# A change to a kernel

A Trainium2 kernel in Tile. Each change is traced through the code before it is run; then its result is given, and at the end why.

## The inputs

From the reference program:

~~~python
kernel_name = 'mk_gps_d2_gnn_r16_9b443a'
~~~

The reference program's inputs, by name, type and shape:

~~~text
x: float32 [625, 1024]
src: int32 [10000]
dst: int32 [10000]
L0_gnn_rms_w: float32 [1024]
L0_gnn_W_down: float32 [1024, 256]
L0_gnn_Wl: float32 [256, 256]
L0_gnn_Wr: float32 [256, 256]
L0_gnn_att: float32 [4, 64]
L0_gnn_W_up: float32 [256, 1024]
L0_mix_W_q: float32 [1024, 1024]
L0_mix_b_q: float32 [1024]
L0_mix_W_k: float32 [1024, 1024]
L0_mix_b_k: float32 [1024]
L0_mix_W_v: float32 [1024, 1024]
L0_mix_b_v: float32 [1024]
L0_mix_W_o: float32 [1024, 1024]
L0_mix_b_o: float32 [1024]
L0_ffn_w_gate: float32 [256, 1024]
L0_ffn_w_up: float32 [256, 1024]
L0_ffn_w_down: float32 [1024, 256]
L1_gnn_W_self0: float32 [1024, 1024]
L1_gnn_W_neigh0: float32 [1024, 1024]
L1_gnn_b0: float32 [1024]
L1_gnn_W_self1: float32 [1024, 1024]
L1_gnn_W_neigh1: float32 [1024, 1024]
L1_gnn_b1: float32 [1024]
L1_mix_Wq: float32 [1024, 1024]
L1_mix_bq: float32 [1024]
L1_mix_Wk: float32 [1024, 1024]
L1_mix_bk: float32 [1024]
L1_mix_Wv: float32 [1024, 1024]
L1_mix_bv: float32 [1024]
L1_mix_Wo: float32 [1024, 1024]
L1_mix_bo: float32 [1024]
L1_ffn_g1: float32 [1024]
L1_ffn_g2: float32 [1024]
L1_ffn_Wq: float32 [1024, 1024]
L1_ffn_Wkc: float32 [256, 1024]
L1_ffn_Wvc: float32 [256, 1024]
L1_ffn_Wo: float32 [1024, 1024]
L1_ffn_Wr: float32 [8, 1024]
L1_ffn_expert_bias: float32 [8]
L1_ffn_sW1: float32 [1024, 1024]
L1_ffn_sW2: float32 [1024, 1024]
L1_ffn_sW3: float32 [1024, 1024]
L1_ffn_eW1: float32 [8, 1024, 1024]
L1_ffn_eW2: float32 [8, 1024, 1024]
L1_ffn_eW3: float32 [8, 1024, 1024]
~~~

## The kernel

This version passes the check below. Parts that the changes do not touch are left out, as marked.

~~~python
from contextlib import ExitStack
import concourse.bass as bass
import concourse.tile as tile
from concourse import mybir
from concourse.masks import make_identity
from concourse._compat import with_exitstack
FP = mybir.dt.float32
BF = mybir.dt.bfloat16
HF = mybir.dt.float16
FR = mybir.dt.float32r
I32 = mybir.dt.int32
AF = mybir.ActivationFunctionType
ALU = mybir.AluOpType
AX = mybir.AxisListType
PSUM = bass.MemoryType.PSUM
DRAM = bass.MemoryType.DRAM
N = 625
NT = 5
P = 125
NP = 626
# ... lines 21 to 37 left out
def gps_kernel(tc: tile.TileContext, w: dict, out: bass.AP):
# ... lines 39 to 42 left out
def attempt(ctx: ExitStack, tc: tile.TileContext, w: dict, out: bass.AP, shifted: bool):
    nc = tc.nc
    const = ctx.enter_context(tc.tile_pool(name="const", bufs=1))
    dram = ctx.enter_context(tc.tile_pool(name="dram", bufs=1, space=DRAM))
# ... lines 47 to 66 left out
    def test(col, src, n, pool):
        p, f = src.shape
        lo = pool.tile([128, n], FP, tag="lo", name="lo", bufs=1)[0:p, 0:f]
        hi = pool.tile([128, n], FP, tag="hi", name="hi", bufs=1)[0:p, 0:f]
        nc.vector.tensor_scalar(lo, src, LEAST, None, op0=ALU.is_ge)
        nc.vector.tensor_scalar(hi, src, MOST, None, op0=ALU.is_le)
        nc.vector.tensor_tensor(lo, lo, hi, op=ALU.mult)
        nc.vector.tensor_reduce(inside[0:p, col:col + 1], lo, AX.X, ALU.min)
    turn = [0]
    def copy(dst, src):
        turn[0] ^= 1
        if turn[0]:
            nc.vector.tensor_copy(dst, src)
        else:
            nc.scalar.activation(dst, src, AF.Copy)
    def rows(pool, src, lo, n, tag, bufs=2):
        t = pool.tile([128, n], FP, tag=tag, name=tag, bufs=bufs)
        nc.sync.dma_start(out=t, in_=src[:, lo:lo + n].to_broadcast([128, n]))
        return t
    class Half:
        def __init__(self, pool, src, c, tag="w", padded=None):
            v = src.rearrange("(k p) n -> p k n", p=128)
            self.parts = []
            for i in range(2):
                t = pool.tile([128, 4, 512], FP, tag=tag, name="w", padded_shape=padded)
                nc.sync.dma_start(out=t, in_=v[:, 4 * i:4 * i + 4, c * 512:(c + 1) * 512])
                self.parts.append(t)
        def __call__(self, k, lo=0, n=512):
            return self.parts[k // 4][:, k % 4, lo:lo + n]
    def group(dst, pairs):
        for i, (lhsT, rhs) in enumerate(pairs):
            made = nc.tensor.matmul(dst, lhsT=lhsT, rhs=rhs, start=(i == 0), stop=(i == len(pairs) - 1))
        latest["pe"] = made.ins.name
    latest = {}
    def behind(ins, name):
        tc.add_manual_dep(ins.ins, name, mybir.DependencyInfo(mybir.DependencyClass.Sync,
                                                              mybir.DependencyReason.DATA), reason="pace")
        return ins
    def feat(name, pairs):
        p = ps2(name)
        for h in range(2):
            group(p[:, h, :HN], [(a, b[:, h * HN:(h + 1) * HN]) for a, b in pairs])
        return p[:, :, :HN]
    def halves(ap):
        return ap.rearrange("p (h n) -> p h n", h=2)
    def nodes(t):
        return slice(t * P, (t + 1) * P)
    def pad(T):
        nc.vector.memset(T[:, :, N:NP], 0.0)
    def transpose_in(T, t, src, finish=None):
        for h in range(2):
            p = ps1("ptr").rearrange("p (c n) -> p c n", c=4)
            for c in range(4):
                k = 4 * h + c
                nc.tensor.transpose(p[:, c, :P], src[:, k * 128:(k + 1) * 128], ident[:P, :P])
            dst = T[:, 4 * h:4 * h + 4, nodes(t)]
            if finish is None:
                copy(dst, p[:, :, :P])
# ... lines 125 to 132 stand in the diff
    CT = CTr if shifted else CTr.bitcast(FP)
    xrows = w["x"].rearrange("(t p) d -> t p d", p=P)
    class Stream:
        def __init__(self):
            self.open = []
        def __call__(self, prep=None, pe=None, after=None, after2=None):
            if prep is not None:
                prep()
            for steps in self.open:
                if steps:
                    steps.pop(0)()
            self.open = [steps for steps in self.open if steps]
            if pe is not None:
                pe()
            self.open.append([f for f in (after, after2) if f is not None])
        def flush(self):
            while self.open:
                self()
                self.open = [steps for steps in self.open if steps]
    wpool = graph.enter_context(tc.tile_pool(name="w", bufs=6))
    big = graph.enter_context(tc.tile_pool(name="big", bufs=2))
    midp = graph.enter_context(tc.tile_pool(name="mid", bufs=4))
    mixed_up = graph.enter_context(ExitStack())
    mix = mixed_up.enter_context(tc.tile_pool(name="mix", bufs=1))
    hand = graph.enter_context(ExitStack())
    hand.enter_context(tc.manual_schedule(engines={
        mybir.EngineType.PE, mybir.EngineType.DVE, mybir.EngineType.Activation,
        mybir.EngineType.Pool, mybir.EngineType.SP}))
    do = Stream()
    hold = {}
    def mid(shape, name):
        return midp.tile(shape, FP, tag="mid", name=name)
    def bigT(name):
        return big.tile([128, KC, NP], FP, tag="big", name=name, padded_shape=[128, KC, 640])
    class LinearAttention:
# ... lines 168 to 173 left out
        def bias(self, src, c, tag):
            t = mix.tile([128, 512], FP, tag=tag, name=tag, bufs=1)
            self.rows_on.dma_start(out=t, in_=src[:, c * 512:(c + 1) * 512].to_broadcast([128, 512]))
# ... lines 177 to 181 left out
        def half(self, c, loaded=False, biased=False):
# ... lines 183 to 189 left out
            self.kv.append(mix.tile([128, 4, 256], FP, tag="kv", name="kv", bufs=2))
        def key(self, t):
            kf, bk, wk = self.kf, self.bk, self.wk
            def pe():
                hold["pk", t] = ps2("pk")[:, 0, :] if self.large else ps1("pk")
                group(hold["pk", t][:P], [(self.xnT[:, k, nodes(t)], wk(k)) for k in range(KC)])
# ... lines 196 to 207 left out
        def value(self, t):
            v, bv, wv = self.v, self.bv, self.wv
            def pe():
                hold["pv", t] = ps2("pv")[:, 0, :] if self.large else ps1("pv")
                group(hold["pv", t][:P], [(self.xnT[:, k, nodes(t)], wv(k)) for k in range(KC)])
# ... lines 213 to 218 left out
        def states(self):
            kf, v, kv = self.kf, self.v, self.kv[-1]
            raw = mix.tile([128, 4, 129], FP, tag="raw", name="raw", bufs=1)
            def state(a):
                def pe():
                    hold["pkv", a] = ps1("pkv")
                    group(hold["pkv", a][:, :129], [(kf[:, t, a * 128:(a + 1) * 128], v[:, t, a, :])
# ... lines 226 to 228 left out
                def after2():
                    mask = blockmask.unsqueeze(1).to_broadcast([128, 4, 128])
                    nc.vector.tensor_tensor(kv[:, :, 0:128], raw[:, :, 0:128], mask, op=ALU.mult)
                    nc.vector.tensor_tensor(kv[:, :, 128:256], raw[:, :, 128:129].to_broadcast([128, 4, 128]), mask,
                                            op=ALU.mult)
                do(None, pe, after, after2 if a == 3 else None)
                self.work(0.6)
            return [lambda a=a: state(a) for a in range(4)]
        def query(self, m):
            if m % 4 == 0:
                self.wq = Half(wpool, w[self.names[0]], m // 4)
            wq = self.wq
            def pe():
                hold["pq"] = feat("pq", [(wq(k, m % 4 * 128, 128), self.xnT[:, k, :]) for k in range(KC)])
            def after():
                pq = hold["pq"]
                qe = mix.tile([128, NP], FP, tag="qe", name="qe", bufs=1)
                nc.scalar.activation(halves(qe), pq, AF.Exp, bias=self.bq[:, m:m + 1])
                qf = mix.tile([128, NP], FP, tag="qf", name="qf", bufs=2)
                nc.scalar.activation(halves(qf), pq, AF.Relu, bias=self.bq[:, m:m + 1])
                nc.vector.scalar_tensor_tensor(qf, qe, 1.0, qf, op0=ALU.min, op1=ALU.add)
                hold["qf", m] = qf
            do(None, pe, after)
            self.work(8.6)
        def answer(self, m, oT):
            kv, a = self.kv[m // 4], m % 4
            def pe():
                hold["pdo"] = [feat("pd", [(kv[:, a, 128:256], hold["qf", m])]),
                               feat("po", [(kv[:, a, 0:128], hold["qf", m])])]
            def after():
                pd, po = hold["pdo"]
                z = mix.tile([128, NP], FP, tag="qe", name="z", bufs=1)
                nc.vector.tensor_scalar(halves(z), pd, 1e-6, None, op0=ALU.add)
                nc.vector.reciprocal(z, z)
                nc.vector.tensor_tensor(halves(oT[:, m, :]), po, halves(z), op=ALU.mult)
            do(None, pe, after)
            self.work(2.3)
    with ExitStack() as st0:
        main = st0.enter_context(tc.tile_pool(name="l0", bufs=1))
        xl1 = main.tile([P, NT, 4, 65], FP, name="xl1")
# ... lines 269 to 274 stand in the diff
            psums.append((psA.enter_context(tc.tile_pool(name="psA", bufs=1, space=PSUM)), 3))
            xin = big.tile([P, NT, D], FP, tag="big", name="xin")
            rows_dma(nc.sync, xin[:, 0, :], xrows[0])
            si = pool.tile([128, EN], I32, name="si")
            di = pool.tile([128, EN], I32, name="di")
            rw = pool.tile([128, KC], FP, name="rw")
            nc.scalar.dma_start(out=rw, in_=w["rms_w"])
            rows_dma(nc.sync, xin[:, 1, :], xrows[1])
            wd = wpool.tile([128, KC, 256], FP, tag="w", name="wd")
            nc.sync.dma_start(out=wd, in_=w["W_down"].rearrange("(k p) n -> p k n", p=128))
            for t in range(2, NT):
                rows_dma(nc.sync, xin[:, t, :], xrows[t])
            wlr = wpool.tile([128, 2, 512], FP, tag="w", name="wlr")
            nc.sync.dma_start(out=wlr[:, :, 0:256], in_=w["gat_Wl"].rearrange("(k p) n -> p k n", p=128))
            nc.sync.dma_start(out=wlr[:, :, 256:512], in_=w["gat_Wr"].rearrange("(k p) n -> p k n", p=128))
            att = pool.tile([128, 256], FP, name="att")
            def load_edges():
                for dst, name in ((si, "src"), (di, "dst")):
                    flat = w[name].rearrange("a b -> (a b)")
                    nc.scalar.dma_start(out=dst[:, 0:EF], in_=flat[0:128 * EF].rearrange("(p t) -> p t", t=EF))
                    nc.scalar.dma_start(out=dst[0:ER, EF:EN], in_=flat[128 * EF:E].rearrange("(p t) -> p t", t=1))
                nc.scalar.dma_start(out=att, in_=w["att"].to_broadcast([128, 256]))
            places = pool.tile([128, NP], HF, name="places")
            nc.gpsimd.iota(places, pattern=[[1, NP]], base=0, channel_multiplier=0,
                           allow_small_or_imprecise_dtypes=True)
            none = pool.tile([128, 440], FP, name="none")
            nc.gpsimd.memset(none, FAR if shifted else 0.0)
            lin = LinearAttention(xnT, ("L0_Wq", "L0_Wk", "L0_bk", "L0_Wv", "L0_bv"), w["L0_bq"],
# ... lines 303 to 310 stand in the diff
            up = pool.tile([128, EN], FP, name="up")
            dm = pool.tile([128, EN], FP, name="dm")
            at = pool.tile([128, EN], I32, name="at")
            def edge_numbers():
                if not shifted:
                    nc.vector.tensor_scalar(att, att, 0.8, None, op0=ALU.mult)
                for dst, src in ((sf, si), (df, di)):
                    nc.vector.memset(dst[:, EF:EN], -1.0)
                    nc.vector.tensor_copy(dst[:, 0:EF], src[:, 0:EF])
                    nc.vector.tensor_copy(dst[0:ER, EF:EN], src[0:ER, EF:EN])
                nc.vector.tensor_scalar(up, df, float(HN), None, op0=ALU.is_ge)
                nc.vector.scalar_tensor_tensor(dm, up, -float(HN), df, op0=ALU.mult, op1=ALU.add)
                nc.vector.tensor_scalar(up, up, 4095.0, 1.0, op0=ALU.mult, op1=ALU.add)
                row, col = (df, sf) if shifted else (sf, df)
                nc.vector.scalar_tensor_tensor(at, row, float(N), col, op0=ALU.mult, op1=ALU.add)
            pad(xnT)
            nc.vector.memset(xl1[:, :, :, 64:65], 1.0)
            counting = [(lo, hi, t) for lo, hi in (((0, 27), (27, 53), (53, EN)) if shifted else ((0, EN),))
                        for t in range(lo, hi)]
            part = dict(done=0, held=0)
            made_ahead = []
            def one_hot():
                t = part["done"] + len(made_ahead)
                slot = ring[:, t % 10, :]
                od, os = slot[:, 0:HN + 1], slot[:, HN + 1:HN + 1 + NP]
                nc.vector.tensor_scalar(od, places[:, 0:HN + 1], dm[:, t:t + 1], up[:, t:t + 1],
                                        op0=ALU.is_equal, op1=ALU.mult)
                nc.vector.tensor_scalar(os, places, sf[:, t:t + 1], None, op0=ALU.is_equal)
                made_ahead.append((od, os))
            def count():
                if part["held"] or part["done"] == EN:
                    return False
                lo, hi, t = counting[part["done"]]
                part["held"] = 2 * (t == hi - 1)
                def prep():
# ... lines 346 to 349 left out
                def pe():
                    od, os = hold["hot"]
                    if t == lo:
                        part["pc"] = psums[-1][0].tile([128, NT, 512], FP, tag="pct", name="pct", bufs=1)
                    for j in range(NT):
                        made = nc.tensor.matmul(part["pc"][:P, j, :HN], lhsT=os[:, nodes(j)],
                                                rhs=od[:, :HN], start=(t == lo), stop=(t == hi - 1))
                    latest["pe"] = made.ins.name
                def decode():
                    for j in range(0, NT, 2):
# ... lines 360 to 364 left out
                        nc.vector.tensor_scalar(u, v, 1728.0 if shifted else 2047.0, BIG, op0=ALU.subtract, op1=ALU.add)
                        nc.vector.tensor_scalar(u, u, BIG, None, op0=ALU.subtract)
                        if lo == 0:
# ... lines 368 to 373 left out
                    if hi == EN:
                        for s in range(NT):
                            nc.vector.tensor_tensor(CTr[:, s, nodes(s)], CT[:, s, nodes(s)], ident[:P, :P],
                                                    op=ALU.add)
                do(prep, pe, decode if t == hi - 1 else None)
                return True
            xlr = mid([P, NT, 512], "xlr")
            xl_d = dram.tile([N, 256], FP, name="xl_d")
            xr_d = dram.tile([N, 256], FP, name="xr_d")
            mv = pool.tile([P, NT, 2], FP, name="mv")
            rstd = pool.tile([P, NT], FP, name="rstd")
            r0 = pool.tile([P, NT], FP, name="r0")
            def norm(t):
                st = pool.tile([P, 2, 6], FP, tag="st", name="st", bufs=2)
                for h in range(2):
                    nc.vector.bn_stats(st[:, h, :], xin[:, t, h * 512:(h + 1) * 512])
                nc.vector.bn_aggr(mv[:, t, :], st)
                rs = rstd[:, t:t + 1]
                nc.scalar.activation(rs, mv[:, t, 1:2], AF.Sqrt, bias=eps_ln[:P], scale=1.0)
                nc.vector.reciprocal(rs, rs)
                nc.vector.tensor_scalar(xin[:, t, :], xin[:, t, :], mv[:, t, 0:1], rs,
                                        op0=ALU.subtract, op1=ALU.mult)
            def root(t):
                rr, rs = r0[:, t:t + 1], rstd[:, t:t + 1]
                nc.vector.scalar_tensor_tensor(rr, mv[:, t, 1:2], rs, rs, op0=ALU.mult, op1=ALU.mult)
                nc.scalar.activation(rr, rr, AF.Sqrt, bias=eps_6[:P], scale=1.0)
                nc.vector.reciprocal(rr, rr)
            def turn_x(t):
                do(None, lambda: transpose_in(xnT, t, xin[:, t, :]))
            def down(t):
                def pe():
                    pd = hold["pd", t] = ps1("pxd").rearrange("p (c n) -> p c n", c=4)
                    for c in range(2):
                        group(pd[:, c, :P], [(wd[:, k, c * 128:(c + 1) * 128], xnT[:, k, nodes(t)])
                                             for k in range(KC)])
                def after():
                    hold["xdT", t] = pool.tile([128, 2, P], FP, tag="xdT", name="xdT", bufs=2)
                    nc.vector.tensor_copy(hold["xdT", t], hold.pop(("pd", t))[:, 0:2, :P])
                do(None, pe, after)
            def left_right(t):
                def pe():
                    hold["pl", t] = ps1("plr")
                    xdT = hold.pop(("xdT", t))
                    group(hold["pl", t][:P], [(xdT[:, k, :], wlr[:, k, :]) for k in range(2)])
                def after():
                    nc.scalar.activation(xlr[:, t, :], hold.pop(("pl", t))[:P], AF.Identity, scale=r0[:, t:t + 1])
                    rows_dma(nc.scalar, xl_d.rearrange("(t p) e -> t p e", p=P)[t], xlr[:, t, 0:256])
                    rows_dma(nc.gpsimd, xr_d.rearrange("(t p) e -> t p e", p=P)[t], xlr[:, t, 256:512])
                do(None, pe, after)
            norm(0)
            norm(1)
            turn_x(0)
            for k in range(4):
                nc.scalar.activation(wd[:, k, :], wd[:, k, :], AF.Identity, scale=rw[:, k:k + 1])
            nc.vector.tensor_tensor(wd[:, 4:KC, :], wd[:, 4:KC, :],
                                    rw[:, 4:KC].unsqueeze(2).to_broadcast([128, 4, 256]), op=ALU.mult)
            turn_x(1)
            load_edges()
            root(0)
            for t in range(NT):
                if t + 2 < NT:
                    norm(t + 2)
                down(t)
                if t + 2 < NT:
                    turn_x(t + 2)
                if t + 1 < NT:
                    root(t + 1)
                if t:
                    left_right(t - 1)
                if t == NT - 2:
                    edge_numbers()
            left_right(NT - 1)
            do.flush()
            ring = big.tile([128, 10, 940], BF, tag="big", name="ring", padded_shape=[128, 10, 1024])
            lin.half(0, loaded=True, biased=True)
            def score(dst, m, n, p):
                by_att = att[0:p].unsqueeze(1).to_broadcast([p, n, 256])
                if shifted:
                    nc.vector.scalar_tensor_tensor(m, m, 0.2, m, op0=ALU.mult, op1=ALU.max)
                    nc.vector.tensor_tensor(m, m, by_att, op=ALU.mult)
                else:
                    nc.vector.scalar_tensor_tensor(m, m, 0.0, by_att, op0=ALU.max, op1=ALU.mult)
                nc.vector.tensor_reduce(dst, m.rearrange("p t (h e) -> p t h e", h=4), AX.X, ALU.add)
                if not shifted:
                    nc.vector.tensor_scalar(dst, dst, LIMIT, None, op0=ALU.min)
            def exp(e):
                if not shifted:
                    nc.scalar.activation(e, e, AF.Exp)
            es = pool.tile([128, EN, 4], FP, name="es")
            G = 2
            groups = [(lo, min(G, EF - lo), 128) for lo in range(0, EF, G)] + [(EF, 1, ER)]
            ab = {}
            def gather(g, j, side):
                lo, n, p = groups[g]
                if j == 0 and side == 0:
                    ab[g] = [pool.tile([128, G, 256], FP, tag=k, name=k, bufs=5) for k in ("ga", "gb")]
                if j < n:
                    src, ix = ((xl_d, si), (xr_d, di))[side]
# ... lines 472 to 477 stand in the diff
                lo, n, p = groups[g]
                a, b = ab.pop(g)
                m = a[0:p, 0:n, :]
                nc.vector.tensor_tensor(m, m, b[0:p, 0:n, :], op=ALU.add)
                score(es[0:p, lo:lo + n, :], m, n, p)
            chunks = [(g, j) for g, (lo, n, p) in enumerate(groups) for j in range(n)]
            def scatter(last):
# ... lines 485 to 494 stand in the diff
                c = pool.tile([P, NT, 4], FP, name="clipped")
# ... lines 496 to 501 stand in the diff
                nc.vector.tensor_tensor(m[:, 0, :], xlr[:, t, 0:256], xlr[:, t, 256:512], op=ALU.add)
                score(own[:, t:t + 1, :], m, 1, P)
                exp(own[:, t:t + 1, :])
                rows = xlr[:, t, 0:256].rearrange("p (h e) -> p h e", h=4)
                if shifted:
                    nc.vector.tensor_copy(xl1[:, t, :, 0:64], rows)
                else:
                    nc.vector.tensor_tensor(m[:, 0, :], xlr[:, t, 0:256], att[:P], op=ALU.mult)
                    nc.vector.tensor_reduce(linear[:, t, :], m.rearrange("p t (h e) -> p (t h) e", h=4), AX.X, ALU.add)
                    part4 = pool.tile([P, 4, 1], FP, tag="part4", name="part4", bufs=2)
                    nc.vector.tensor_scalar(part4[:, :, 0], linear[:, t, :], -4.0 * LINEAR, 4.0 * LINEAR,
                                            op0=ALU.max, op1=ALU.min)
# ... lines 514 to 521 stand in the diff
                    score_group(beat["scored"])
                    beat["scored"] += 1
            def raise_all(last):
                while beat["raised"] <= min(last, beat["scored"] - 1):
                    lo, n, p = groups[beat["raised"]]
                    exp(es[0:p, lo:lo + n, :])
                    beat["raised"] += 1
            def one_beat():
                g = beat["g"]
                beat["g"] += 1
                if 5 <= g < NT + 5:
                    self_loops(g - 5)
                if lags[1] > lags[0]:
                    raise_all(g - lags[1])
                    scores(g - lags[0])
                else:
                    scores(g - lags[0])
                    raise_all(g - lags[1])
                for j in range(G):
                    if g < len(groups):
                        gather(g, j, 0)
                        scatter(g - lags[2] - 1)
                        gather(g, j, 1)
                    scatter(g - lags[2])
            def work(us):
                beat["us"] += us
                while beat["us"] >= 2.0 + 5.2 * min(beat["g"], 6) + 8.6 * max(beat["g"] - 6, 0) and chunks:
                    one_beat()
            work(0.0)
            states = []
            for c in range(2):
                if c:
                    lin.half(c)
                for t in range(NT):
# ... lines 556 to 561 left out
                states.append(lin.states())
# ... lines 563 to 570 left out
            psums.append((psB, 2))
# ... lines 572 to 576 left out
            def mixed(t, ks=range(KC), keep=None, then=None, paced=True, cs=(0, 1)):
                for c in cs:
                    def pe(c=c):
                        if c == 0 and ks[0] == 0:
                            hold["px", t] = ps2("px1")
                        for k in ks:
                            made = nc.tensor.matmul(hold["px", t][:P, c, :], lhsT=oT[:, k, nodes(t)], rhs=wo[c](k),
                                                    start=(k == 0), stop=(k == KC - 1 and keep is not None))
                        latest["pe"] = made.ins.name
# ... lines 586 to 600 left out
            def weight_means():
                def pe():
                    hold["pm"] = ps1("pm")
                    group(hold["pm"][:, 0:3], [(ones, part3)])
# ... lines 605 to 615 left out
            for m in range(KC):
                if m + 1 < KC:
                    lin.query(m + 1)
                else:
                    mixed(0, range(6), paced=False)
                lin.answer(m, oT)
                if m < 3:
                    raw.append(mid([128, 2 * D], "raw"))
                    nc.sync.dma_start(out=raw[m].rearrange("p (k n) -> p k n", n=(256, 256, D)[m]),
                                      in_=w[("w_gate", "w_up", "w_down")[m]].rearrange("(k p) n -> p k n", p=128))
                elif m < 5:
                    wo.append(Half(wpool, w["L0_Wo"], m - 3))
            wu = wpool.tile([128, 2, D], FP, tag="w", name="wu")
            nc.sync.dma_start(out=wu, in_=w["W_up"].rearrange("(k p) n -> p k n", p=128))
            bo = [lin.bias(w["L0_bo"], c, tag) for c, tag in enumerate(("bk_t", "bv_t"))]
            dn = mix.tile([128, 2, D], BF, tag="kv", name="dn", bufs=2)
            gu = wpool.tile([128, KC, 512], BF, tag="w", name="gu", padded_shape=[128, KC, 512])
            made = [gu[:, :, 0:256], gu[:, :, 256:512], dn]
            lags[:] = 1, 1, 2
            kept = mid([P, 2, 512], "kept")
            mixed(3, keep=kept, then=weight_sums)
            mixed(0, range(6, KC))
            weight_means()
            for t in (1, 2):
                mixed(t)
                ternary(t)
            ternary(0)
            do.flush()
            while chunks:
                one_beat()
            if not shifted:
                test_linear()
        xpool = ctx.enter_context(tc.tile_pool(name="xpool", bufs=1, side="right", reuse_waits="tile"))
        x = xpool.tile([P, NT, D], FP, name="x")
        late = st0.enter_context(tc.tile_pool(name="l0r", bufs=1, reuse_waits="tile"))
# ... lines 651 to 658 stand in the diff
            if shifted:
                exps(t, tb)
            for s in range(NT):
                nc.vector.tensor_tensor(pT[:, s], tb[:, s].rearrange("p d h -> p h d"),
                                        CT[:, s, nodes(t)].unsqueeze(1).to_broadcast([P, 4, P]), op=ALU.mult)
        def exps(t, tb):
            for h in range(4):
                sc = mix.tile([P, NP], FP, tag="qe", name="sc", bufs=1)[:, 0:N].unsqueeze(2)
                nc.sync.dma_start(out=sc, in_=table[0:N * N, :].rearrange("(t p s) h -> t p s h", t=NT, p=P)
                                  [t][:, :, h:h + 1])
                mx = late.tile([P, 1], FP, tag="mx", name="mx", bufs=1)
                nc.vector.tensor_reduce(mx, sc, AX.XY, ALU.max)
                nc.vector.tensor_scalar(mx, mx, -1.0, None, op0=ALU.mult)
                nc.scalar.activation(sc, sc, AF.Exp, bias=mx, scale=1.0)
                for s in range(NT):
                    def pe():
                        pp = ps1("pexT")
                        nc.tensor.transpose(pp[:P, :P], sc[:, nodes(s), 0], ident[:P, :P])
                        nc.vector.tensor_copy(tb[:, s, :, h], pp[:P, :P])
                    do(None, pe)
        dens = late.tile([P, NT, 4], FP, name="dens")
        def sums(t):
            pT = hold.pop(("pT", t))
            def pe():
                pg4 = hold["pg"] = ps1("pg")[:, :260].rearrange("p (h e) -> p h e", h=4)
                for h in range(4):
                    group(pg4[:P, h, :], [(pT[:, s, h, :], xl1[:, s, h, :]) for s in range(NT)])
            def after():
                pg4 = hold["pg"]
                nc.vector.tensor_scalar(dens[:, t, :], pg4[:P, :, 64], 1e-16 if shifted else 1e-30, None, op0=ALU.add)
                den = late.tile([P, 4], FP, tag="den", name="den", bufs=2)
                nc.vector.reciprocal(den, dens[:, t, :])
                go = hold["go"] = late.tile([P, 4, 64], FP, tag="go", name="go", bufs=1)
                nc.vector.tensor_tensor(go, pg4[:P, :, 0:64],
                                        den.unsqueeze(2).to_broadcast([P, 4, 64]), op=ALU.mult)
# ... lines 694 to 731 left out
        def quantise(dst, src, r):
            nc.vector.tensor_reduce(r, src, AX.X, ALU.max, apply_absolute_value=True)
# ... lines 734 to 736 left out
            nc.vector.tensor_scalar(dst, src, sx, MAGIC, op0=ALU.mult, op1=ALU.add)
        def ffn(t):
# ... lines 739 to 759 left out
            def f2():
                def pe():
                    hold["pgu"] = ps1("pgu")
                    group(hold["pgu"][:P], [(qT[:, k, 0:P], gu[:, k, :]) for k in range(KC)])
# ... lines 764 to 782 left out
            def f4():
                def pe():
                    hold["pdn"] = ps2("pdn")
                    for c in range(2):
                        group(hold["pdn"][:P, c, :], [(hT[:, k, 0:P], dn[:, k, c * 512:(c + 1) * 512])
# ... lines 788 to 800 left out
            def f5():
                def pe():
                    for h in range(2):
# ... lines 804 to 806 left out
                        nc.scalar.activation(xnT1[:, 4 * h:4 * h + 4, nodes(t)], p[:, :, :P], AF.Copy)
# ... lines 808 to 810 left out
        for t in range(NT):
            rows_dma(nc.gpsimd, x[:, t, :], xrows[t])
# ... lines 813 to 825 left out
        for p in range(NT + 2):
# ... lines 827 to 840 left out
            if p == 0:
                xnT1 = bigT("xnT1")
                nc.gpsimd.memset(xnT1[:, :, N:NP], 0.0)
                lin1 = LinearAttention(xnT1, ("L1_Wq", "L1_Wk", "L1_bk", "L1_Wv", "L1_bv"), w["L1_bq"],
                                       lambda us: None, nc.gpsimd)
# ... lines 846 to 883 left out
    sage = mixed_up.enter_context(tc.tile_pool(name="sage", bufs=1, reuse_waits="tile"))
# ... lines 885 to 888 left out
    def degrees():
        for t in range(NT):
            nc.vector.tensor_tensor(CTr[:, t, nodes(t)], CT[:, t, nodes(t)], ident[:P, :P], op=ALU.subtract)
        def pe():
            pdeg = hold["pdeg"] = ps2("pdeg")
            for h in range(2):
                group(pdeg[:, h, :HN], [(ones[:P, :], CT[:, s, h * HN:(h + 1) * HN]) for s in range(NT)])
        def after():
            nc.vector.tensor_scalar(halves(dinv), hold["pdeg"][:, :, :HN], 1.0, None, op0=ALU.max)
            if not shifted:
# ... lines 899 to 905 left out
    def inverses():
        def on_partitions():
            own = mix.tile([P, NP], FP, tag="qe", name="own", bufs=1)[:, 0:N].rearrange("p (t n) -> p t n", t=NT)
            nc.vector.tensor_tensor(own, dinv[:P, 0:N].rearrange("p (t n) -> p t n", t=NT),
                                    ident[:P, :P].unsqueeze(1).to_broadcast([P, NT, P]), op=ALU.mult)
            nc.vector.tensor_reduce(dinvT, own, AX.X, ALU.add)
        return [lambda: nc.vector.reciprocal(dinv, dinv), on_partitions]
    def split(src, high, low):
        nc.scalar.activation(high, src, AF.Copy)
        if not shifted:
            nc.vector.tensor_tensor(low, src, high.bitcast(FP), op=ALU.subtract)
    NUM = FP if shifted else FR
# ... lines 918 to 943 left out
    xnh.append([midp.tile([P, NT, 512], NUM, tag="mid", name="xnh"), sage.tile([P, NT, 512], NUM, name="xnl")])
# ... lines 945 to 950 left out
    for k in range(KC):
        if k == 1:
            lin1.answer(KC - 1, oT)
        if k % 4 == 0:
            meanT.append(mid([128, 4, NP], "meanT"))
        def pe():
            p = hold["pa"] = ps2("pa")
            for h in range(2):
                group(p[:, h, 0:HN + 1], [(xp[:, s, k % 4 * 128:k % 4 * 128 + 128],
                                           CTr[:, s, h * (HN - 1):h * (HN - 1) + HN + 1])
                                          for xp in xnh[k // 4][:1 if shifted else 2] for s in range(NT)])
        def after(k=k):
# ... lines 963 to 968 left out
    for m in range(KC):
        if m % 4 == 0:
            ws, wn = Half(wpool, w["W_self0"], m // 4), Half(wpool, w["W_neigh0"], m // 4)
            hT.append(mid([128, 4, NP], "hT"))
            b_t = mix.tile([128, D], FP, tag="kv", name="b_t", bufs=2)
            nc.sync.dma_start(out=b_t, in_=w[("b1", "L1_bo")[m // 4]].to_broadcast([128, D]))
# ... lines 975 to 980 left out
        def after(m=m):
# ... lines 982 to 984 left out
    def neighbours(c):
        zc = big.tile([P, 2, NT, 512], NUM, tag="big", name="z")
        z.append(zc)
        wn1 = Half(wpool, w["W_neigh1"], c)
        ws.append(Half(wpool, w["W_self1"], c))
        wo.append(Half(wpool, w["L1_Wo"], c))
        for t in range(NT):
            def pe():
                hold["pz"] = ps1("pz")
                group(hold["pz"][:P], [(hT[k // 4][:, k % 4, nodes(t)], wn1(k)) for k in range(KC)])
# ... lines 995 to 1003 left out
    def by_gain(dst, src, which, h, n):
        g = g_t[:, which, 4 * h:4 * h + 4].unsqueeze(2).to_broadcast([128, 4, n])
        nc.vector.tensor_tensor(dst, src, g, op=ALU.mult)
# ... lines 1007 to 1013 left out
    for b in range(NB_MIN, NB):
        nc.gpsimd.dma_start(out=y_d[b * 128:(b + 1) * 128, :].rearrange("p (a n) -> p a n", a=4),
                            in_=zero.unsqueeze(1).to_broadcast([128, 4, 256]))
# ... lines 1017 to 1036 left out
    def turn_rows(T, t, which):
        xs = hold.pop(("xs", t))
        do(None, lambda: transpose_in(T, t, xs, lambda dst, src, h: by_gain(dst, src, which, h, P)))
    def last_of(t, c):
        def pe():
            p = hold["px"] = ps2("px3")
            group(p[:P, 0, :], [(hT[k // 4][:, k % 4, nodes(t)], ws[c](k)) for k in range(KC)]
                  + [(oT[:, k, nodes(t)], wo[c](k)) for k in range(KC)])
            group(p[:P, 1, :], [(CTr[:, s, nodes(t)], z[c][:, i, s, :]) for i in range(1 if shifted else 2)
# ... lines 1046 to 1069 left out
    def value(t):
        def pe():
            hold["pv"] = ps1("pvc")
            group(hold["pv"][:P, :256], [(nxT[:, k, nodes(t)], wvc[:, k, :]) for k in range(KC)])
        do(None, pe, lambda: copy(vc[:, t, :], hold["pv"][:P, :256]))
    def in_halves(name, pairs, dst):
        def piece(h):
            def pe():
                if h == 0:
                    hold[name] = ps2(name)
                group(hold[name][:, h, :HN], [(a, b[:, h * HN:(h + 1) * HN]) for a, b in pairs])
            do(None, pe, (lambda: copy(halves(dst), hold[name][:, :, :HN])) if h else None)
        return piece
    def query(head, a):
        dst = qT[head % 2][:, a, :]
        return in_halves(f"pq{a}", [(wq[head // 2](k, (2 * (head % 2) + a) * 128, 128), nxT[:, k, :])
                                    for k in range(KC)], dst)
    qT = []
    for i in range(2):
        qT.append(mid([128, 2, NP], "qT"))
# ... lines 1090 to 1110 left out
    def shifted_attention():
        pT = big.tile([128, NT, D], FP, tag="big", name="pT")[:P, :, 0:NP]
        nc.gpsimd.memset(pT[:, :, N:NP], 0.0)
        def score(head, t):
            q = qT[head % 2]
            def pe():
                psc = hold["psc", t] = ps2("psc")
                for h in range(2):
                    group(psc[:P, h, :HN], [(q[:, a, nodes(t)], kcT[:, a, h * HN:(h + 1) * HN]) for a in range(2)])
# ... lines 1120 to 1134 left out
        def turn_scores(t):
            def pe():
                pr, _ = hold.pop(("pr", t))
                pp = hold["pp"] = [ps1("ppT").rearrange("p (c n) -> p c n", c=4) for i in range(2)]
                for s in range(NT):
                    nc.tensor.transpose(pp[s // 4][:P, s % 4, :P], pr[:, nodes(s)], ident[:P, :P])
            def after():
                pp = hold["pp"]
                nc.vector.tensor_copy(pT[:, 0:4, nodes(t)], pp[0][:P, :, :P])
                nc.scalar.activation(pT[:, 4, nodes(t)], pp[1][:P, 0, :P], AF.Copy)
# ... lines 1145 to 1170 left out
    def attention():
        ring = big.tile([128, 8, 640], FP, tag="big", name="ring")
# ... lines 1173 to 1176 left out
        def score(head, s):
            q = qT[head % 2]
            def pe():
                psc = hold["psc", s] = ps2("psc")
                for h in range(2):
                    group(psc[:P, h, :HN], [(kcT[:, a, nodes(s)], q[:, a, h * HN:(h + 1) * HN]) for a in range(2)])
# ... lines 1183 to 1234 left out
    (shifted_attention if shifted else attention)()
# ... lines 1236 to 1243 left out
    def project(t):
# ... lines 1245 to 1248 left out
        def pe():
            hold["pX", t] = ps2("pX2")
            for c in range(2):
                group(hold["pX", t][:P, c, :], [(aT[:, k, nodes(t)], wo[c](k)) for k in range(KC)])
        def after():
# ... lines 1254 to 1262 left out
            rows_dma(nc.scalar, rows_d[nodes(t), :], xs)
# ... lines 1264 to 1273 left out
    def hidden_halves(m):
# ... lines 1275 to 1277 left out
        def piece(h):
            def pe():
                if h == 0:
                    hold["p13"] = [ps2("p1"), ps2("p3")]
                for p, wt in zip(hold["p13"], (w1, w3)):
                    group(p[:, h, :HN], [(wt(k, m % 4 * 128, 128), tT[:, k, h * HN:(h + 1) * HN])
# ... lines 1284 to 1301 left out
    nc.gpsimd.dma_start(out=eb_t, in_=w["expert_bias"].to_broadcast([P, NE]))
    lg = pool.tile([P, NT, NE], FP, name="lg")
    lgT = pool.tile([NE, NP], FP, name="lgT")
    def logits():
        hold["plT"] = ps2("plgT")
        for h in range(2):
            group(hold["plT"][:NE, h, :HN], [(wr[:, k, :], tT[:, k, h * HN:(h + 1) * HN]) for k in range(KC)])
    def turn_logits():
        pl = hold["pl"] = ps1("plg")
        for t in range(NT):
            nc.tensor.transpose(pl[:P, t * NE:(t + 1) * NE], lgT[:, nodes(t)], ident[:NE, :NE])
# ... lines 1313 to 1315 left out
    before = pool.tile([P, P], FP, name="before")
# ... lines 1317 to 1333 left out
    nc.vector.tensor_tensor(lg, hold["pl"][:P, 0:NT * NE].rearrange("p (t e) -> p t e", t=NT),
                            eb_t.unsqueeze(1).to_broadcast([P, NT, NE]), op=ALU.add)
    def wide(v):
        return v.unsqueeze(2).to_broadcast([P, NT, NE])
# ... lines 1338 to 1347 left out
    for i in range(2):
# ... lines 1349 to 1358 left out
        best.append(m)
        hots.append(hot)
# ... lines 1361 to 1370 left out
    def ranks():
        hold["prt"] = ps1("prt")
        group(hold["prt"][:P, 0:NT * NE], [(before, flat)])
        group(hold["prt"][:P, NT * NE:2 * NT * NE], [(ones[:P, :P], flat)])
        group(hold["prt"][:P, 2 * NT * NE:2 * NT * NE + 4], [(ones[:, :P], inside)])
# ... lines 1376 to 1397 left out
    nc.vector.tensor_tensor(rank, rank, first_blk.unsqueeze(1).to_broadcast([P, NT, NE]), op=ALU.add)
# ... lines 1399 to 1411 left out
    nc.vector.tensor_tensor(in_slot, count_up.unsqueeze(1).to_broadcast([P, 2 * NT, 128]),
                            at_h[:, 0, :].unsqueeze(2).to_broadcast([P, 2 * NT, 128]), op=ALU.is_equal)
    in_blk = pool.tile([P, 2 * NT, NB], HF, name="in_blk")
    nc.vector.tensor_tensor(in_blk, count_up[:, 0:NB].unsqueeze(1).to_broadcast([P, 2 * NT, NB]),
                            at_h[:, 1, :].unsqueeze(2).to_broadcast([P, 2 * NT, NB]), op=ALU.is_equal)
    nc.vector.tensor_tensor(in_blk, in_blk, token.rearrange("p i t -> p (i t)").unsqueeze(2)
                            .to_broadcast([P, 2 * NT, NB]), op=ALU.mult)
    slots = pool.tile([128, NB], I32, name="slots")
    nc.vector.tensor_tensor(blk, blk, ends[3].unsqueeze(1).to_broadcast([P, NB, NE]), op=ALU.is_ge)
# ... lines 1421 to 1429 left out
    def tokens():
        hold["psl"] = ps1("psl")
        group(hold["psl"][:, 0:NB], [(in_slot[:, i, :], in_blk[:, i, :]) for i in range(2 * NT)])
# ... lines 1433 to 1437 left out
    def block(b):
# ... lines 1439 to 1442 left out
        nc.gpsimd.indirect_dma_start(out=xg, out_offset=None, in_=rows_d[:, :],
# ... lines 1444 to 1452 left out
        for c in range(2):
            w1, w3 = Half(wpool, W1, c), Half(wpool, W3, c)
            pu = ps2("pu")
            group(pu[:, 0, :], [(xgT[:, k, :], w1(k)) for k in range(KC)])
            group(pu[:, 1, :], [(xgT[:, k, :], w3(k)) for k in range(KC)])
# ... lines 1458 to 1466 left out
        py = ps2("pyb")
        for c in range(2):
            w2 = Half(midp, W2, c, tag="mid", padded=[128, 4, 645])
            group(py[:, c, :], [(hb[:, k, :], w2(k)) for k in range(KC)])
# ... lines 1471 to 1490 left out
    if not shifted:
        again = nc.values_load(meta[0:1, NB + 1:NB + 2], min_val=0, max_val=512,
                               skip_runtime_bounds_check_because="512 less four sums of up to 128 ones and zeros")
    with tc.manual_schedule(engines={mybir.EngineType.PE, mybir.EngineType.DVE, mybir.EngineType.Pool}):
        def fetch(t):
            pair = []
            for i, (tag, n) in enumerate((("xg", 2), ("yb", 2))):
                yg = pool.tile([128, D], FP, tag=tag, name="yg", bufs=n)
                nc.gpsimd.indirect_dma_start(out=yg, out_offset=None, in_=y_d[:, :],
                                             in_offset=bass.IndirectOffsetOnAxis(ap=place[:, i, t:t + 1], axis=0))
                pair.append(yg)
            return pair
        def shared(t):
            for c in range(2):
                pp = ps1("py")
                group(pp[:P], [(hT[:, k, nodes(t)], sw2[k // 5][:, k % 5, c * 512:(c + 1) * 512])
# ... lines 1507 to 1514 left out
        for t in range(NT):
# ... lines 1516 to 1521 left out
            if t + 2 < NT:
                pairs.append(fetch(t + 2))
            rows_dma(nc.sync, out[nodes(t), :], x[:, t, :])
    return again
def _layout(i):
# ... lines 1527 to 1533 left out
    return {
        "x": i["x"],
        "src": i["src"].reshape(P, ET),
        "dst": i["dst"].reshape(P, ET),
# ... lines 1538 to 1599 left out
~~~

## The check

Each version is built for the chip and then run in the instruction-level simulator with its race detector on. The run must end, and the outputs must be finite and agree with the reference within bounds. A version can fail by a data race, a semaphore race, a deadlock, NaN or inf, wrong values, a read of memory that it has not written, or a refusal by the build. The simulator fills memory that was never written with NaN and refuses most reads of bytes that still belong to an earlier tile. Tile gives a tile its slot at its first write; tiles of one tag take their slots in the order in which the code first writes them, while other ready work may be reordered; a deadlock over slots is found when the kernel is built.

## Change 1, to the kernel above

~~~diff
--- before.py
+++ after.py
@@ -125,8 +125,7 @@
             else:
                 finish(dst, p[:, :, :P], h)
     def rows_dma(eng, dst, src):
-        eng.dma_start(out=dst[0:112], in_=src[0:112])
-        eng.dma_start(out=dst[112:P], in_=src[112:P])
+        return [eng.dma_start(out=dst[lo:hi], in_=src[lo:hi]) for lo, hi in ((0, 112), (112, P))]
     graph = ctx.enter_context(ExitStack())
     gpool = graph.enter_context(tc.tile_pool(name="graph", bufs=1))
     CTr = gpool.tile([P, NT, NP], FP if shifted else FR, tag="CT", name="CT")
@@ -269,6 +268,7 @@
         table = dram.tile([128 * 3080, 4], FP, name="table")
         tview = table[0:N * N, :].rearrange("(u p d) h -> p u (d h)", u=NT, p=P)
         xnT = bigT("xnT")
+        scored = []
         with ExitStack() as edges:
             pool = edges.enter_context(tc.tile_pool(name="l0e", bufs=1))
             psA = edges.enter_context(ExitStack())
@@ -303,8 +303,8 @@
                                   lambda us: work(us), nc.sync)
             lin.biases(0)
             lin.wk = Half(wpool, w["L0_Wk"], 0)
-            nc.sync.dma_start(out=table.rearrange("(p a b) h -> p a (b h)", p=128, a=28),
-                              in_=none.unsqueeze(1).to_broadcast([128, 28, 440]))
+            zeros = nc.sync.dma_start(out=table.rearrange("(p a b) h -> p a (b h)", p=128, a=28),
+                                      in_=none.unsqueeze(1).to_broadcast([128, 28, 440]))
             lin.wv = Half(wpool, w["L0_Wv"], 0)
             sf = pool.tile([128, EN], FP, name="sf")
             df = pool.tile([128, EN], FP, name="df")
@@ -472,6 +472,7 @@
                     got = nc.gpsimd.indirect_dma_start(
                         out=ab[g][side][0:p, j, :], out_offset=None, in_=src[:, :],
                         in_offset=bass.IndirectOffsetOnAxis(ap=ix[0:p, lo + j:lo + j + 1], axis=0))
+                    beat["put"] = False
                     if j == 0 and side == 0 and "pe" in latest:
                         behind(got, latest["pe"])
             def score_group(g):
@@ -485,10 +486,14 @@
                 if chunks and chunks[0][0] <= min(last, beat["raised"] - 1):
                     g, j = chunks.pop(0)
                     lo, n, p = groups[g]
-                    nc.gpsimd.indirect_dma_start(
+                    if beat["put"] and not shifted:
+                        nc.gpsimd.memset(apart, 0.0)
+                    beat["put"] = True
+                    put = nc.gpsimd.indirect_dma_start(
                         out=table[:, :],
                         out_offset=bass.IndirectOffsetOnAxis(ap=at[0:p, lo + j:lo + j + 1], axis=0),
                         in_=es[0:p, lo + j, :], in_offset=None)
+                    filled(put)
             own = pool.tile([P, NT, 4], FP, name="own")
             linear = pool.tile([P, NT, 4], FP, name="linear")
             def test_linear():
@@ -496,6 +501,14 @@
                 nc.vector.tensor_scalar(c, linear, -4.0 * LINEAR, 4.0 * LINEAR, op0=ALU.max, op1=ALU.min)
                 nc.vector.tensor_tensor(c, c, linear, op=ALU.is_equal)
                 nc.vector.tensor_reduce(inside[:P, 3:4], c, AX.XY, ALU.min)
+            def filled(put):
+                if shifted:
+                    return
+                behind(put, zeros.ins.name)
+                tc.declare_no_dep(put.ins, group="filled", reason="equal places get equal scores")
+                tc.add_to_no_dep_group("filled", put.ins)
+                scored.append(put.ins.name)
+            apart = pool.tile([1, 1], FP, name="apart")
             diagonal = table[0:N * (N + 1), :].rearrange("(s d) h -> s d h", d=N + 1)[:, 0, :]
             def self_loops(t):
                 m = pool.tile([P, 1, 256], FP, tag="xd", name="gs", bufs=1)
@@ -514,8 +527,8 @@
                     nc.scalar.activation(xl1[:, t, :, 64:65], part4, AF.Exp, scale=0.25)
                     nc.vector.tensor_tensor(xl1[:, t, :, 0:64], rows,
                                             xl1[:, t, :, 64:65].to_broadcast([P, 4, 64]), op=ALU.mult)
-                rows_dma(nc.scalar, diagonal[nodes(t), :], own[:, t, :])
-            beat = dict(us=0.0, g=0, scored=0, raised=0)
+                filled(nc.scalar.dma_start(out=diagonal[nodes(t), :], in_=own[:, t, :]))
+            beat = dict(us=0.0, g=0, scored=0, raised=0, put=False)
             lags = [4, 5, 6]
             def scores(last):
                 while beat["scored"] <= min(last, len(groups) - 1):
@@ -651,8 +664,10 @@
         def load_table(t):
             hold["tb", t] = mid([P, NT, P, 4], "tb")
             if not shifted:
-                rows_dma(nc.gpsimd, hold["tb", t].rearrange("p s d h -> p s (d h)"),
-                         tview[:, :, t * 4 * P:(t + 1) * 4 * P])
+                for read in rows_dma(nc.gpsimd, hold["tb", t].rearrange("p s d h -> p s (d h)"),
+                                     tview[:, :, t * 4 * P:(t + 1) * 4 * P]):
+                    for name in scored:
+                        behind(read, name)
         def weigh(t):
             tb, pT = hold.pop(("tb", t)), mid([P, NT, 4, P], "pT")
             hold["pT", t] = pT
~~~

### Trace

**Step 1, the diff in order.**
- `rows_dma`: same two transfers (0:112 and 112:125), now returned as a list.
- `scored = []`: a Python list made in the `l0` block, outside `edges`.
- `zeros`: names the SP transfer that fills `table`.
- `gather`: sets `beat["put"] = False` after each issued gather.
- `scatter`: a Pool memset of `apart` if the previous indirect transfer was a scatter, then `filled(put)`.
- `filled`: an edge to `zeros`, a no-dependency group named "filled", and a name appended to `scored`. `apart` is a new [1, 1] FP tile.
- `self_loops`: the diagonal store becomes one 125-partition transfer on the Activation queue and goes through `filled`. `beat` gains `put`.
- `load_table`: both reads get an edge to every name in `scored`.

**Step 2, do the other callers of `rows_dma` survive?** They ignore the return value. The list has two transfers in the old order, with lo:hi of (0,112) and (112,125). 112 + 13 = 125, so every partition is still moved.

**Step 3, names.** `filled`, `apart` and `beat` are closure names defined after `scatter`. The first calls come through `work`, below all three definitions. `beat` holds `put=False` before any gather or scatter. `zeros` is bound before `load_edges()` is called. `load_table` sees `scored`, which is bound earlier in `attempt`. No name is read unbound.

**Step 4, `apart`.** `nc.gpsimd.memset(apart, 0.0)` writes SBUF from Pool, which is legal; no one reads the tile. It adds 4 bytes of data in `l0e`, a small addition to the space total. In the shifted build it is never written; `linear` is likewise allocated and unused there, because each printed use of `linear` is under `not shifted`. All memsets are on Pool and hit partition 0, so one core does them in turn.

**Step 5, the flag by hand.** In a beat with gathers, j=0 issues gather side 0, maybe scatter, gather side 1, scatter; the flag is False before each scatter that follows a gather. When `g >= len(groups)`, only `scatter(g - lags[2])` runs, so from the second on the flag is True and a memset is issued. The last group (EF, 1, ER) has n = 1: at j=1 no gather is issued and the flag stays True, giving a memset between scatters. Memsets never touch `table`, `es` or `at`. They are no completion wait for a scatter.

**Step 6, can a scatter land before the zero fill?** The old chain of writes to `table` gave this order. With group edges dropped, a later scatter could lose its path to the fill. `behind(put, zeros.ins.name)` adds a Sync edge for each scatter and each diagonal store. The fill was issued earlier in the program, so the edge points backwards and forms no cycle. The Trainium skill ("DMA: Bandwidth & Descriptors") says two transfers are ordered only through the completion semaphore, and this edge is exactly such a wait. First scatter, middle scatter and last scatter all pass through the same line.

**Step 7, can a table read pass a scatter?** An ordinary history might tie a read to the last writer only, and earlier scatters are no longer behind it. `for name in scored: behind(read, name)` ties each of the two reads of each `load_table(t)` to every writer. Is `scored` complete? `while chunks: one_beat()` ends before the `edges` block closes, so all scatters are issued. Self loops occur at g = 5 to 9, t = 0 to 4; the beats reach the group count, so all five stores are there. The reads therefore wait for both queues. In the shifted build `filled` returns at once, so neither list nor group is used and the ordinary dependencies stay.

**Step 8, sources.** Scatters read `es[0:p, lo + j, :]` and `at`; `beat["raised"] - 1` gates the scatter after `exp`. The group names only members of "filled", so the edges to `exp` on Activation and to `edge_numbers` on DVE remain. The diagonal store reads `own[:, t, :]`, written just above by `score` and `exp`. The pool release depends on all accessors, so `es` and `own` do not rely on the last scatter standing for the others.

**Step 9, writers against writers.** Two scatters, or a scatter and a diagonal store, may now be in flight together. If an edge repeats in the list, both write one place. Are the values equal? Both gather the same rows of `xl_d` and `xr_d`, add, apply `score` and `exp` with identical operations per element, and give the same four floats. An edge with src equal to dst meets the diagonal place; `self_loops` adds `xlr[:, t, 0:256]` and `xlr[:, t, 256:512]`, the same bytes that were stored to the DRAM copies, and calls the same `score` and `exp`. Either order leaves the same data, so wrong values are excluded. Neither write accumulates, so no update can be lost.

**Step 10, does the detector object?** Physically these are unordered writes to one DRAM tensor, and `out=table[:, :]` names the whole of it. The code declares them with `declare_no_dep` and `add_to_no_dep_group`, with a reason. The printed lines do not show whether the declaration reaches the race detector, nor whether an edge recorded at issue is dropped afterwards. If it is not dropped, the old order persists. If it is dropped and not passed on, a data race is reported. This stays the open risk.

**Step 11, the diagonal store and semaphores.** The destination [125, 4] has row step 626·4 elements; N·(N+1) = 391250 rows lies inside 394240. On HWDGE the engine count is the largest divisor of 125 up to 16, hence 5, and only the full 16 counts as complete. Many gathers were already in flight unordered on the Pool queue, so several scatters outstanding is the same kind of load for Tile's semaphores. No slot is newly waited on, and every added edge points to an earlier instruction, which excludes a cycle.

**Step 12, weighing.** Fill, reads, sources and values are each closed by a line. The riskiest access is a pair of concurrent scatters into `table`; equal values and the declared group "filled" cover it, while `behind(read, name)` protects the readers. The forecast is a pass, with a reported data race as the main alternative.

Verdict before the run: it passes the check (chance of passing: 66 in 100).

### Result

The version failed with a data race.

~~~text
RaceCondition: Single-core race (core 0)
WRITE(table_99) without proper synchronization with prior op WRITE(table_99) that updates DMASW4_49 to 80, but this WRITE only waited on DMASW4_49 >= 64. Both are SDMA packets (numbered per (queue, engine) ring, over the whole run, in the order their producers registered them): prior is packet #36 on SWDGE queue 0 (qPoolDynamic) engine 7; current is packet #39 on SWDGE queue 0 (qPoolDynamic) engine 7: same ring (engine 7), but no packet from #36 up to (not including) #39 carries DMB or WB, and a bit on the later packet itself orders nothing before it. Remedy: DMB or WB on the earlier packet (o [cut]
Prior Instruction I-750 :  PL DMACopy wait:S[Activation_49]>=29 out=[dt.float32@table_99_set:[[4, 394240], [1, 4]]] in=[dt.float32@es_431_set:[[316, 128], [1, 4]], dt.int32@at_151_set:[[79, 128], [1, 1]], R[Pool_last_index_748]] queue=qPoolDynamic mode=Copy oob_is_err=True cce_op=AluOpType.bypass single_packet=False ant_dge_precooked=False  update:S[DMASW4_49]+=16
Current Instruction I-759 :  PL DMACopy wait:S[DMASW7_49]>=64 out=[dt.float32@table_99_set:[[4, 394240], [1, 4]]] in=[dt.float32@es_431_set+4:[[316, 128], [1, 4]], dt.int32@at_151_set+1:[[79, 128], [1, 1]], R[Pool_last_index_757]] queue=qPoolDynamic mode=Copy oob_is_err=True cce_op=AluOpType.bypass single_packet=False ant_dge_precooked=False  update:S[DMASW7_49]+=16
~~~

## Why change 1 failed

Another version passed the same check. Against the failing version (the hunks that bear on the fault; 5 others are left out):

~~~diff
--- before.py
+++ after.py
@@ -486,14 +487,10 @@
                 if chunks and chunks[0][0] <= min(last, beat["raised"] - 1):
                     g, j = chunks.pop(0)
                     lo, n, p = groups[g]
-                    if beat["put"] and not shifted:
-                        nc.gpsimd.memset(apart, 0.0)
-                    beat["put"] = True
-                    put = nc.gpsimd.indirect_dma_start(
+                    nc.gpsimd.indirect_dma_start(
                         out=table[:, :],
                         out_offset=bass.IndirectOffsetOnAxis(ap=at[0:p, lo + j:lo + j + 1], axis=0),
                         in_=es[0:p, lo + j, :], in_offset=None)
-                    filled(put)
             own = pool.tile([P, NT, 4], FP, name="own")
             linear = pool.tile([P, NT, 4], FP, name="linear")
             def test_linear():
@@ -501,14 +498,6 @@
                 nc.vector.tensor_scalar(c, linear, -4.0 * LINEAR, 4.0 * LINEAR, op0=ALU.max, op1=ALU.min)
                 nc.vector.tensor_tensor(c, c, linear, op=ALU.is_equal)
                 nc.vector.tensor_reduce(inside[:P, 3:4], c, AX.XY, ALU.min)
-            def filled(put):
-                if shifted:
-                    return
-                behind(put, zeros.ins.name)
-                tc.declare_no_dep(put.ins, group="filled", reason="equal places get equal scores")
-                tc.add_to_no_dep_group("filled", put.ins)
-                scored.append(put.ins.name)
-            apart = pool.tile([1, 1], FP, name="apart")
             diagonal = table[0:N * (N + 1), :].rearrange("(s d) h -> s d h", d=N + 1)[:, 0, :]
             def self_loops(t):
                 m = pool.tile([P, 1, 256], FP, tag="xd", name="gs", bufs=1)
@@ -527,8 +516,8 @@
                     nc.scalar.activation(xl1[:, t, :, 64:65], part4, AF.Exp, scale=0.25)
                     nc.vector.tensor_tensor(xl1[:, t, :, 0:64], rows,
                                             xl1[:, t, :, 64:65].to_broadcast([P, 4, 64]), op=ALU.mult)
-                filled(nc.scalar.dma_start(out=diagonal[nodes(t), :], in_=own[:, t, :]))
-            beat = dict(us=0.0, g=0, scored=0, raised=0, put=False)
+                rows_dma(nc.scalar, diagonal[nodes(t), :], own[:, t, :])
+            beat = dict(us=0.0, g=0, scored=0, raised=0)
             lags = [4, 5, 6]
             def scores(last):
                 while beat["scored"] <= min(last, len(groups) - 1):
~~~

`scatter` issues an indirect transfer with `out=table[:, :]`, so Tile counts each one as a write of the whole table (`[[4, 394240], [1, 4]]`). `filled(put)` puts it in the no-dependency group "filled", which drops Tile's wait on the preceding scatter.

The first pair comes in the beat with g = 6. `scatter(0)` at j = 0 pops chunk (0, 0), which is I-750, reading `es` at offset 0 and `at` at 0. At j = 1 it pops (0, 1), which is I-759, reading `es` at +4 and `at` at +1. I-750 raises DMASW4_49 to 80. The message finds only DMASW4_49 >= 64 behind I-759, whose printed wait is on DMASW7_49. The shared ring gives no order either, since no packet carries DMB or WB.

The deciding rule, from the message, is that two overlapping writes need an ordering wait; the declaration did not exempt them. The DMA page agrees that one queue does not order writes.

The repair deletes `filled` and its calls, so the passing version has Tile's ordinary write-after-write waits. That cures the missing order.

Chip harm is unclear. Repeated places get equal scores, but the page says SDMA does read-modify-write below 512 B, and these elements are 16 B. It does not say whether neighbouring entries can be lost.

The trace in hindsight. Step 10 reached the place and left it open: "If it is dropped and not passed on, a data race is reported". Step 12 then counted the declared group "filled" as cover, with nothing in the code showing that the detector honours it. The printed code showed `out=table[:, :]` on every scatter and no edge in `filled` except the one to `zeros`.

Step 9 argued that repeated places get equal values, which does not supply order between the writes. Its "no update can be lost" also ignored the read-modify-write of transfers under 512 B.

Step 11 likened outstanding scatters to outstanding gathers as a load on the semaphores, which says nothing about order. Gathers only read DRAM and write separate parts of tiles, while scatters all write one tensor.

Step 5 rightly said that the memsets are no completion wait, but it did not go on to ask what then orders two scatters. Two gathers stand between the first two scatters, so no memset is issued there at all. It also slipped on the tail: the beat of the last group already leaves the flag True after its scatters, so the first scatter of the next beat gets a memset too, not only those "from the second on".

To carry over. When a change removes dependencies between indirect DMA writes whose output names a whole DRAM tensor, look for a completion wait between each two writes that can overlap. Equal values, a declared no-dependency group or a shared queue do not supply that wait.
